# Attention pipeline: attn ring depth, lag between scores and times-v, and the grouping of heads within a step

A Trainium2 kernel in raw Bass, reviewed for correctness before it was run.

## The reference

~~~python
import numpy as np
import jax
import jax.numpy as jnp
def _softmax(x, axis=-1):
    return jax.nn.softmax(x, axis=axis)
def _gelu(x):
    return jax.nn.gelu(x, approximate=True)
def _silu(x):
    return jax.nn.silu(x)
def _sigmoid(x):
    return jax.nn.sigmoid(x)
def _layernorm(x, axis=-1, eps=1e-05):
    m = jnp.mean(x, axis=axis, keepdims=True)
    v = jnp.var(x, axis=axis, keepdims=True)
    return (x - m) / jnp.sqrt(v + eps)
def _scatter_add(tgt, idx, src, axis=0):
    return tgt.at[idx].add(src)
def _segment_sum(src, seg, n):
    return jax.ops.segment_sum(src, seg, n)
kernel_name = 'mk_seq_postln_d1_jaxref_r8_78047f'
def setup_inputs(seed: int=0):
    np.random.seed(seed)
    _w = jnp.asarray
    def _L0_attn_setup():
        import jax, jax.numpy as jnp
        import numpy as np
        D_MODEL = 128
        NUM_HEADS = 16
        HEAD_DIM = D_MODEL // NUM_HEADS
        LN_EPS = 1e-05
        def _layernorm(x, gamma, beta):
            mu = jnp.mean(x, axis=-1, keepdims=True)
            var = jnp.mean(jnp.square(x - mu), axis=-1, keepdims=True)
            return (x - mu) * jax.lax.rsqrt(var + LN_EPS) * gamma + beta
        key = jax.random.key(seed)
        ks = jax.random.split(key, 7)
        B, S, D = (2, 256, D_MODEL)
        x = jax.random.normal(ks[0], (B, S, D), dtype=jnp.float32)
        lim1 = 1.0 / np.sqrt(D)
        W1 = jax.random.uniform(ks[1], (D, 4 * D), minval=-lim1, maxval=lim1, dtype=jnp.float32)
        b1 = jax.random.uniform(ks[2], (4 * D,), minval=-lim1, maxval=lim1, dtype=jnp.float32)
        W2 = jax.random.uniform(ks[3], (D, D), minval=-lim1, maxval=lim1, dtype=jnp.float32)
        b2 = jax.random.uniform(ks[4], (D,), minval=-lim1, maxval=lim1, dtype=jnp.float32)
        gamma = jnp.ones((D,), dtype=jnp.float32)
        beta = jnp.zeros((D,), dtype=jnp.float32)
        return {'x': x, 'W1': W1, 'b1': b1, 'W2': W2, 'b2': b2, 'gamma': gamma, 'beta': beta}
    _L0_attn_in = _L0_attn_setup()
    def _L0_ffn_setup():
        import jax, jax.numpy as jnp
        import numpy as np
        BLOCK = 16
        _GRID = jnp.array([0.0, 0.5, 1.0, 1.5, 2.0, 3.0, 4.0, 6.0], dtype=jnp.float32)
        _MID = jnp.array([0.25, 0.75, 1.25, 1.75, 2.5, 3.5, 5.0], dtype=jnp.float32)
        def fp4_quant_dequant(x):
            shape = x.shape
            xb = x.reshape(shape[:-1] + (shape[-1] // BLOCK, BLOCK))
            scale = jnp.max(jnp.abs(xb), axis=-1, keepdims=True) / 6.0
            scale = jnp.maximum(scale, jnp.float32(1e-12))
            xn = xb / scale
            idx = jnp.searchsorted(_MID, jnp.abs(xn))
            q = _GRID[idx] * jnp.sign(xn) * scale
            return q.reshape(shape)
        def fp4_linear(x, w):
            xq = fp4_quant_dequant(x)
            wq = fp4_quant_dequant(w)
            return jnp.einsum('bsk,nk->bsn', xq, wq)
        key = jax.random.key(seed)
        k1, k2, k3, k4 = jax.random.split(key, 4)
        H, I = (128, 352)
        x = jax.random.normal(k1, (4, 512, H), dtype=jnp.float32)
        w_gate = jax.random.normal(k2, (I, H), dtype=jnp.float32) * 0.02
        w_up = jax.random.normal(k3, (I, H), dtype=jnp.float32) * 0.02
        w_down = jax.random.normal(k4, (H, I), dtype=jnp.float32) * 0.02
        return {'x': x, 'w_gate': w_gate, 'w_up': w_up, 'w_down': w_down}
    _L0_ffn_in = _L0_ffn_setup()
    _d = {'L0_attn_x': _L0_attn_in['x'], 'L0_attn_W1': _L0_attn_in['W1'], 'L0_attn_b1': _L0_attn_in['b1'], 'L0_attn_W2': _L0_attn_in['W2'], 'L0_attn_b2': _L0_attn_in['b2'], 'L0_attn_gamma': _L0_attn_in['gamma'], 'L0_attn_beta': _L0_attn_in['beta'], 'L0_ffn_w_gate': _L0_ffn_in['w_gate'], 'L0_ffn_w_up': _L0_ffn_in['w_up'], 'L0_ffn_w_down': _L0_ffn_in['w_down']}
    _x0 = _d['L0_attn_x']
    _d['L0_attn_x'] = jax.random.normal(jax.random.fold_in(jax.random.key(seed), 1), (1, 2048, 128), dtype=_x0.dtype)
    del _x0
    return _d
def reference(L0_attn_x, L0_attn_W1, L0_attn_b1, L0_attn_W2, L0_attn_b2, L0_attn_gamma, L0_attn_beta, L0_ffn_w_gate, L0_ffn_w_up, L0_ffn_w_down):
    def _L0_attn_ref(x, W1, b1, W2, b2, gamma, beta):
        import jax, jax.numpy as jnp
        import numpy as np
        D_MODEL = 128
        NUM_HEADS = 16
        HEAD_DIM = D_MODEL // NUM_HEADS
        LN_EPS = 1e-05
        def _layernorm(x, gamma, beta):
            mu = jnp.mean(x, axis=-1, keepdims=True)
            var = jnp.mean(jnp.square(x - mu), axis=-1, keepdims=True)
            return (x - mu) * jax.lax.rsqrt(var + LN_EPS) * gamma + beta
        B, S, D = x.shape
        H, Dh = (NUM_HEADS, HEAD_DIM)
        x_proj = jax.nn.silu(x @ W1 + b1)
        u, v, q, k = jnp.split(x_proj, 4, axis=-1)
        qh = q.reshape(B, S, H, Dh)
        kh = k.reshape(B, S, H, Dh)
        vh = v.reshape(B, S, H, Dh)
        scores = jnp.einsum('bqhd,bkhd->bhqk', qh, kh)
        attn = jax.nn.silu(scores) / S
        av = jnp.einsum('bhqk,bkhd->bqhd', attn, vh).reshape(B, S, D)
        y = _layernorm(av * u, gamma, beta) @ W2 + b2
        return y
    def _L0_ffn_ref(x, w_gate, w_up, w_down):
        import jax, jax.numpy as jnp
        import numpy as np
        BLOCK = 16
        _GRID = jnp.array([0.0, 0.5, 1.0, 1.5, 2.0, 3.0, 4.0, 6.0], dtype=jnp.float32)
        _MID = jnp.array([0.25, 0.75, 1.25, 1.75, 2.5, 3.5, 5.0], dtype=jnp.float32)
        def fp4_quant_dequant(x):
            shape = x.shape
            xb = x.reshape(shape[:-1] + (shape[-1] // BLOCK, BLOCK))
            scale = jnp.max(jnp.abs(xb), axis=-1, keepdims=True) / 6.0
            scale = jnp.maximum(scale, jnp.float32(1e-12))
            xn = xb / scale
            idx = jnp.searchsorted(_MID, jnp.abs(xn))
            q = _GRID[idx] * jnp.sign(xn) * scale
            return q.reshape(shape)
        def fp4_linear(x, w):
            xq = fp4_quant_dequant(x)
            wq = fp4_quant_dequant(w)
            return jnp.einsum('bsk,nk->bsn', xq, wq)
        gate = fp4_linear(x, w_gate)
        y = fp4_linear(x, w_up)
        h = jax.nn.silu(gate) * y
        return fp4_linear(h, w_down)
    x = L0_attn_x
    x = _layernorm(x + _L0_attn_ref(x, L0_attn_W1, L0_attn_b1, L0_attn_W2, L0_attn_b2, L0_attn_gamma, L0_attn_beta), axis=-1)
    x = _layernorm(x + _L0_ffn_ref(x, L0_ffn_w_gate, L0_ffn_w_up, L0_ffn_w_down), axis=-1)
    return x
_drawn_inputs = setup_inputs
def setup_inputs(seed=0):
    import zlib
    import numpy as np
    out = dict(_drawn_inputs(seed))
    spreads = {'L0_attn_gamma': (1.0, 0.2), 'L0_attn_beta': (0.0, 0.1)}
    factors = {'L0_ffn_w_gate': 5.591, 'L0_ffn_w_up': 5.341, 'L0_ffn_w_down': 5.36}
    for name, (base, spread) in spreads.items():
        noise = np.random.default_rng([zlib.crc32(name.encode()), seed]).standard_normal(out[name].shape)
        drawn = base * np.exp(spread * noise) if base else spread * noise
        out[name] = jnp.asarray(drawn.astype(out[name].dtype))
    for name, factor in factors.items():
        out[name] = (out[name] * factor).astype(out[name].dtype)
    return out
~~~

## The kernel before

This version passed the check below.

Parts that the change does not touch are left out, as marked.

~~~python
from contextlib import ExitStack
import concourse.bass as bass
from concourse import mybir
F32 = mybir.dt.float32
BF16 = mybir.dt.bfloat16
U32 = mybir.dt.uint32
ALU = mybir.AluOpType
ACT = mybir.ActivationFunctionType
AX_X = mybir.AxisListType.X
P = 128
EPS = 1e-5
BLOCK = 16
FP4_MAX = 6.0
SCALE_MIN = 1e-12
JUST_BELOW = 1.0 - 2.0 ** -22
EXPONENT = 0x7F800000
Q_TERMS = (0, 0, 1, 1, 0, 2)
K_TERMS = (0, 1, 0, 1, 2, 0)
WIDTHS = (256,) * 6 + (128,) * 4
class Count:
    def __init__(self):
        self.n = 0
    def next(self):
        self.n += 1
        return self.n
def build(nc, x, W1, b1, W2, b2, gamma, beta, w_gate, w_up, w_down, out):
    _, S, D = x.shape
    FF = w_gate.shape[0]
    HD = 8
    CH = 512
    NCH = S // CH
    KT = S // P
    TPC = CH // P
    SLOTS = 8
    M = 4
    FEAT = 3
    PARTS = 5
    TERMS = len(Q_TERMS)
    RING = 3
    SB = 3
    LAG = 2
    WARM_UP = 6
    KEEP_WARM = {"y": 5, "xqT": 27, "gate": 2, "hqT": 22, "down": 2}
    FT = [(0, P), (P, P), (2 * P, FF - 2 * P)]
    NBF = FF // BLOCK
    NBD = D // BLOCK
    assert D == P and len(FT) == 3 and sum(WIDTHS) == S
    x_v = x[0].rearrange("(t p) d -> p t d", p=P)
    out_v = out[0].rearrange("(t p) d -> p t d", p=P)
    Q0 = [sum(WIDTHS[:c]) for c in range(len(WIDTHS))]
    STEPS = [(c, g, i) for c, w in enumerate(WIDTHS) for g in range(M * w // CH) for i in range(KT)]
    BEGIN = [STEPS.index((c, 0, 0)) for c in range(len(WIDTHS))] + [len(STEPS)]
    M_ORDER = (0, 2, 1, 3)
    def ms(c, g):
        per = CH // WIDTHS[c]
        return M_ORDER[g * per:(g + 1) * per]
    AV = [6 + c % 2 for c in range(len(WIDTHS))]
    def spare_bank(at):
        return 13 - AV[STEPS[at - LAG][0]] if at >= LAG else 7
    PREP_AT = {1: ("v", 1), 3: ("k", 1280), 6: ("v", 2), 8: ("k", 1792), 10: ("v", 3), 12: ("u", 0),
               14: ("q", 256), 16: ("u", 1), 18: ("q", 512), 20: ("u", 2), 22: ("q", 1024), 24: ("u", 3),
               26: ("q", 1536), 28: ("w2", 0), 30: ("gate", 0), 32: ("up", 0), 33: ("down", 0)}
    TAIL = KT - 1
    WIDE, DENSE = KT - 6, KT - 2
    EVEN = {"y": 3, "xqT": 7, "gate": 9, "up": 11, "hqT": 15, "down": 17}
    ODD = {"y": 18, "xqT": 22, "gate": 24, "up": 26, "hqT": 30, "down": 31}
    TILE_AT = {t: (BEGIN[t // 2 + 1], ODD if t % 2 else EVEN) for t in range(WIDE)}
    for t in range(WIDE, DENSE):
        TILE_AT[t] = (BEGIN[WIDE // 2 + 1] + LAG + 12 * (t - WIDE),
                      {"y": 0, "xqT": 4, "gate": 5, "up": 7, "hqT": 10, "down": 11})
    TILE_AT[DENSE] = (BEGIN[-2] + LAG, {"y": 0, "xqT": 4, "gate": 6, "up": 8, "hqT": 12, "down": 13})
    JOB_AT = {at: (kind, i, None) for at, (kind, i) in PREP_AT.items()}
    for t, (base, offsets) in TILE_AT.items():
        JOB_AT |= {base + d: (kind, 0, t) for kind, d in offsets.items()}
    JOBS = [JOB_AT[at] for at in sorted(JOB_AT)]
    JOB_BANK = [spare_bank(at) for at in sorted(JOB_AT)]
    job_no = {job: k for k, job in enumerate(JOBS)}
    ACT_JOBS = [k for k, (kind, i, tile) in enumerate(JOBS)
                if kind in ("k", "q", "v", "u") or (kind == "gate" and tile is not None)]
    VEC_JOBS = [k for k in range(len(JOBS)) if k not in ACT_JOBS]
    def chunk_of(tile):
        return max(c for c in range(len(WIDTHS)) if Q0[c] <= tile * P)
    UNITS = [("k", 0, 256), ("q", 0, 256), ("k", 256, 512), ("k", 768, 512), ("k", 1280, 512), ("k", 1792, 256),
             ("q", 256, 256), ("q", 512, 512), ("q", 1024, 512), ("q", 1536, 512)]
    unit_no = {unit[:2]: n for n, unit in enumerate(UNITS)}
    with ExitStack() as ctx:
        def sb(name, shape, dt=F32):
            return ctx.enter_context(nc.sbuf_tensor(name, shape, dt))
        def sem(name):
            return ctx.enter_context(nc.semaphore(name))
        ps = ctx.enter_context(nc.psum_tensor("ps", [P, 8, CH], F32))
        ident = sb("ident", [P, P])
        mean_mat = sb("mean_mat", [P, P])
        ones_row = sb("ones_row", [1, P])
        minus_half = sb("minus_half", [P, 1])
        eps_col = sb("eps_col", [P, 1])
        zeros = sb("zeros", [P, CH], BF16)
        table_probe = sb("table_probe", [P, 1])
        x_sb = sb("x_sb", [P, KT, D])
        w1_sb = sb("w1_sb", [D, 4 * D])
        w1_qk = sb("w1_qk", [D, 2, D])
        b1_col = sb("b1_col", [P, 3])
        BV = 3 * 32
        b1v_rows = sb("b1v_rows", [BV, D])
        b1v_resid = sb("b1v_resid", [BV, D])
        b1v_parts = sb("b1v_parts", [BV, 3, D], BF16)
        ones_bf16 = sb("ones_bf16", [BV, P], BF16)
        w2_sb = sb("w2_sb", [D, D])
        b2_row = sb("b2_row", [1, D])
        gamma_col = sb("gamma_col", [P, 1])
        beta_col = sb("beta_col", [P, 1])
        beta_mat = sb("beta_mat", [P, P])
        w2_gamma = sb("w2_gamma", [D, D])
        w2_centred = sb("w2_centred", [D, D])
        y_bias = sb("y_bias", [P, D])
        wgate_n = sb("wgate_n", [P, 3, D])
        wup_n = sb("wup_n", [P, 3, D])
        wdown_n = sb("wdown_n", [P, FF])
        wgate_t = sb("wgate_t", [D, FF])
        wup_t = sb("wup_t", [D, FF])
        wdown_t = sb("wdown_t", [P, 3, D])
        xT = sb("xT", [D, S])
        feat = sb("feat", [P, FEAT, CH])
        parts = sb("parts", [P, PARTS, 3, CH], BF16)
        uT = sb("uT", [P, S])
        v_sb = sb("v_sb", [P, 2, TPC * D])
        v_pad = sb("v_pad", [P, KT, M, D])
        k_stack = sb("k_stack", [P, SLOTS, S], BF16)
        q_stack = sb("q_stack", [P, SLOTS, S], BF16)
        attn = sb("attn", [P, RING, 2, 2, CH])
        zu = sb("zu", [P, CH])
        class Rows:
            def __init__(self, buffers):
                (self.stats, self.mv, self.ve, self.rstd, self.amax, self.scale, self.rscale, self.x1p,
                 self.x1, self.xn, self.magic, self.gate, self.hqT, self.x2) = buffers
        shapes = {"stats": [P, 6], "mv": [P, 3, 2], "ve": [P, 1], "rstd": [P, 3], "amax": [P, NBF],
                  "scale": [P, NBF], "rscale": [P, NBF], "x1p": [P, D], "x1": [P, D],
                  "xn": [P, FF], "magic": [P, FF], "gate": [P, FF], "hqT": [P, 3, P], "x2": [P, D]}
        ROWS = [Rows([sb(f"{name}_{k}", shape) for name, shape in shapes.items()]) for k in "ab"]
        TAIL_ROWS = [ROWS[tile % 2] for tile in range(TAIL, KT)]
        xqT = sb("xqT", [D, 2, P])
        TAIL_SMALL, TAIL_GATE, TAIL_UP = (6, 7), (0, 4), (1, 5)
        x_loaded = [sem(f"x_loaded{n}") for n in range(5)]
        zeros_ready, ident_ready, consts_ready = sem("zeros_ready"), sem("ident_ready"), sem("consts_ready")
        b1_rows_loaded, b1_permuted, b1_made = sem("b1_rows_loaded"), sem("b1_permuted"), sem("b1_made")
        b1_ready = sem("b1_ready")
        b1v_loaded, b1v_ready = sem("b1v_loaded"), sem("b1v_ready")
        w1_kq_loaded, w1_uv_loaded, w1_k_ready = sem("w1_kq_loaded"), sem("w1_uv_loaded"), sem("w1_k_ready")
        w1_q_ready, w_loaded = sem("w1_q_ready"), sem("w_loaded")
        head_mm, head_act = sem("head_mm"), sem("head_act")
        split_done = sem("split_done")
        stack_zeroed, v_zeroed_early, v_zeroed, v_padded = (sem("stack_zeroed"), sem("v_zeroed_early"), sem("v_zeroed"),
                                                            sem("v_padded"))
        stacked = [sem(f"stacked{n}") for n in range(len(UNITS))]
        stacked_by_pool = [sem(f"stacked_by_pool{n}") for n in range(3)]
        scores_ready, attn_ready = sem("scores_ready"), sem("attn_ready")
        av_done, av_taken = sem("av_done"), sem("av_taken")
        job_made, job_by_act, job_by_vec = sem("job_made"), sem("job_by_act"), sem("job_by_vec")
        w2_ready, wq_ready = sem("w2_ready"), sem("wq_ready")
        vec_order, pool_order = sem("vec_order"), sem("pool_order")
        var_ready, rstd_ready = sem("var_ready"), sem("rstd_ready")
        xq_ready, hq_ready = sem("xq_ready"), sem("hq_ready")
        tail_y, tail_xqT, tail_xqT_copied = sem("tail_y"), sem("tail_xqT"), sem("tail_xqT_copied")
        tail_gate, tail_silu, tail_up = sem("tail_gate"), sem("tail_silu"), sem("tail_up")
        tail_hqT, tail_hqT_copied, tail_down = sem("tail_hqT"), sem("tail_hqT_copied"), sem("tail_down")
        x2_ready, out_written = sem("x2_ready"), [sem(f"out_written{k}") for k in "ab"]
        HEAD = [("xT", 0, 256, 0), ("k", 0, 256, 1), ("q", 0, 256, 2), ("xT", 256, 512, 3), ("xT", 768, 512, 4),
                ("k", 256, 512, 5), ("xT", 1280, 512, 7), ("xT", 1792, 256, 0), ("v", 0, 512, 6),
                ("k", 768, 512, 7)]
        head_last = {job[3]: n for n, job in enumerate(HEAD)}
        head_no = {job[:2]: n for n, job in enumerate(HEAD)}
        X_LOADS = [(job[1], job[2]) for job in HEAD if job[0] == "xT"]
        xT_all = max(n for n, job in enumerate(HEAD) if job[0] == "xT") + 1
        W_LOADS = 9
        block = ctx.enter_context(nc.Block())
        b1_rows, b1_rows_by_feature = ROWS[1].gate[0:4, 0:D], ROWS[1].magic[0:4, 0:D]
        def zero_rows(eng, n):
            kind, start, w = UNITS[n]
            to = k_stack if kind == "k" else q_stack
            for t in range(TERMS, HD):
                eng.dma_start(to[t::8, :, start:start + w], zeros[:, 0:w]).then_inc(stacked[n], 16)
        def stack(eng, n, chosen=range(TERMS), by_pool=False):
            done = stacked_by_pool[n] if by_pool else stacked[n]
            kind, start, w = UNITS[n]
            to, terms = (k_stack, K_TERMS) if kind == "k" else (q_stack, Q_TERMS)
            for part in range(3):
                eng.wait_ge(split_done, 3 * n + part + 1)
                for t in (t for t in chosen if terms[t] == part):
                    eng.dma_start(to[t::8, :, start:start + w], parts[:, n % PARTS, part, 0:w]).then_inc(done, 16)
        SHARES = [((0, 1, 4), (2, 5, 3)), ((0, 2, 5), (1, 4, 3)), ((0, 1, 4), (2, 5, 3))]
        BY_DMA = [len(SHARES[0][0]), len(SHARES[1][0]), len(SHARES[2][0]) + HD - TERMS]
        def wait_stack(eng, n):
            if n < len(SHARES):
                eng.wait_ge(stacked[n], 16 * BY_DMA[n])
                eng.wait_ge(stacked_by_pool[n], 16 * len(SHARES[n][1]))
            else:
                eng.wait_ge(stacked[n], 16 * HD)
# ... lines 198 to 200 left out
        def load_x(sp, n):
            tiles = slice(X_LOADS[n][0] // P, (X_LOADS[n][0] + X_LOADS[n][1]) // P)
            sp.dma_start(x_sb[:, tiles, :], x_v[:, tiles, :]).then_inc(x_loaded[n], 16)
        @block.sync
        def _(sp):
# ... lines 206 to 209 left out
            sp.wait_ge(zeros_ready, 1)
            for n in range(3, len(X_LOADS)):
                load_x(sp, n)
            zero_rows(sp, unit_no[("k", 256)])
# ... lines 214 to 216 left out
            for start in (768, 1280, 1792):
                zero_rows(sp, unit_no[("k", start)])
                stack(sp, unit_no[("k", start)])
            for n in range(unit_no[("q", 256)], len(UNITS)):
                zero_rows(sp, n)
                stack(sp, n)
# ... lines 223 to 228 left out
        def _(pool):
# ... lines 230 to 234 left out
            pool.affine_select(out=ident[:, :], in_=ident[:, :], compare_op=ALU.not_equal, fill=1.0,
                               base=0, pattern=[[-1, P]], channel_multiplier=1).then_inc(ident_ready, 1)
            pool.memset(v_pad[:, 0:TPC, :, :], 0.0).then_inc(v_zeroed_early, 1)
            pool.memset(ones_row[:, :], 1.0)
            pool.memset(mean_mat[:, :], 1.0 / D)
            pool.memset(minus_half[:, :], -0.5)
            pool.memset(eps_col[:, :], EPS)
            pool.memset(beta_mat[:, :], 1.0).then_inc(consts_ready, 1)
            pool.wait_ge(b1v_loaded, 3 * 16)
            link(pool.tensor_copy(b1v_parts[:, 0, :], b1v_rows[:, :]))
            link(pool.tensor_tensor(b1v_resid[:, :], b1v_rows[:, :], b1v_parts[:, 0, :], ALU.subtract))
            link(pool.tensor_copy(b1v_parts[:, 1, :], b1v_resid[:, :]))
            link(pool.tensor_tensor(b1v_parts[:, 2, :], b1v_resid[:, :], b1v_parts[:, 1, :], ALU.subtract))
            link(pool.tensor_copy(b1v_parts[32:33, 0, :], b1v_parts[32:33, 1, :]))
            pool.tensor_copy(b1v_parts[64:65, 0, :], b1v_parts[64:65, 2, :]).then_inc(b1v_ready, 1)
            pool.wait_ge(stack_zeroed, 2)
            for n in range(3):
                stack(pool, n, SHARES[n][1], by_pool=True)
            def pad_v(c):
                if c:
                    pool.wait_ge(v_zeroed, c)
                else:
                    pool.wait_ge(v_zeroed_early, 1)
                if ("v", c * CH) in head_no:
                    pool.wait_ge(head_act, head_no[("v", c * CH)] + 1)
                else:
                    pool.wait_ge(job_by_act, ACT_JOBS.index(job_no[("v", c, None)]) + 1)
                for m in range(M):
                    src = v_sb[:, c % 2, :].rearrange("p (t j n) -> p t j n", t=TPC, j=4)
                    to = v_pad[:, c * TPC:(c + 1) * TPC, m, :].rearrange("p t (j n) -> p t j n", j=4)
                    cols = slice(m * HD, (m + 1) * HD)
                    last = pool.tensor_copy(to[:, :, :, cols], src[:, :, :, cols])
                last.then_inc(v_padded, 1)
            pad_v(0)
            loads = [(w2_sb[:, :], W2), (gamma_col[:, :], gamma.rearrange("(p a) -> p a", a=1)),
                     (beta_col[:, :], beta.rearrange("(p a) -> p a", a=1)),
                     (b2_row[:, :], b2.rearrange("(a n) -> a n", a=1))]
            for to, w in ((wgate_n, w_gate), (wup_n, w_up)):
                loads += [(to[:, 0:2, :], w[0:2 * P, :].rearrange("(t p) d -> p t d", p=P)),
                          (to[0:FT[2][1], 2, :], w[2 * P:FF, :])]
            loads.append((wdown_n[:, :], w_down))
            assert len(loads) == W_LOADS
            with nc.allow_non_contiguous_dma(reason="gamma and beta onto partitions"):
                for to, frm in loads:
                    pool.dma_start(to, frm).then_inc(w_loaded, 16)
            pad_v(1)
            pad_v(2)
            pad_v(3)
            var_no = Count()
            def rstd(r, which):
                pool.wait_ge(var_ready, var_no.next())
                link(pool.tensor_tensor(r.ve[:, :], r.mv[:, which, 1:2], eps_col[:, :], ALU.add))
                pool.tensor_tensor(r.rstd[:, which:which + 1], r.ve[:, :], minus_half[:, :],
                                   ALU.pow).then_inc(rstd_ready, 1)
            for tile in range(TAIL):
                for which in range(3):
                    rstd(ROWS[tile % 2], which)
            for which in range(3):
                rstd(ROWS[TAIL % 2], which)
        @block.tensor
        def _(pe):
            def mm(to, lhsT, rhs, start=True, stop=True):
                return pe.matmul(to, lhsT, rhs, start=start, stop=stop, skip_group_check=True)
            def columns(n, strips):
                step = 32 if strips else n
                return [slice(a, min(a + step, n)) for a in range(0, n, step)]
            def mm_rows(bank, a, lhsT, rhs, n, m=P, strips=True, **kw):
                for rows in columns(m, strips):
                    last = mm(ps[rows, bank, a:a + n], lhsT[:, rows], rhs, **kw)
                return last
            def turn(bank, a, src, n, m=P):
                return pe.transpose(ps[0:m, bank, a:a + n], src[:, 0:m], ident[0:n, 0:n])
            def turn_in_strips(bank, a, src):
                return mm_rows(bank, a, src, ident[:, :], P)
            def project(bank, kind, start, w, strips=True):
                weights = {"u": w1_sb[:, 0:D], "q": w1_qk[:, 0, :], "k": w1_qk[:, 1, :]}[kind]
                return mm_rows(bank, 0, weights, xT[:, start:start + w], w, strips=strips)
            def project_v(bank, c, strips=True):
                for i in range(TPC):
                    t = (c * TPC + i) * P
                    mm_rows(bank, i * P, xT[:, t:t + P], w1_sb[:, D:2 * D], P, strips=strips, start=(i == 0), stop=False)
                return mm_rows(bank, 0, ones_bf16, b1v_parts[:, 0:1, :].broadcast_to([BV, TPC, D]), CH, strips=strips,
                               start=False)
            pe.wait_ge(zeros_ready, 1)
            for _ in range(WARM_UP):
                mm(ps[:, 7, :], zeros[:, 0:P], zeros[:, :])
            pe.wait_ge(ident_ready, 1)
            before = {}
            for n, (kind, start, w, bank) in enumerate(HEAD):
                if bank in before:
                    pe.wait_ge(head_act, before[bank] + 1)
                before[bank] = n
                if kind == "xT":
                    pe.wait_ge(x_loaded[X_LOADS.index((start, w))], 16)
                    for i in range(w // P):
                        last = pe.transpose(ps[:, bank, i * P:(i + 1) * P], x_sb[:, start // P + i, :], ident[:, :])
                else:
                    pe.wait_ge(head_act, max(k for k, job in enumerate(HEAD)
                                             if job[0] == "xT" and job[1] < start + w) + 1)
                    if kind == "v":
                        pe.wait_ge(b1_ready, 1)
                        pe.wait_ge(b1v_ready, 1)
                        pe.wait_ge(w1_uv_loaded, 16)
                        last = project_v(bank, start // CH, strips=False)
                    else:
                        pe.wait_ge(w1_k_ready if kind == "k" else w1_q_ready, 1)
                        last = project(bank, kind, start, w, strips=False)
                last.then_inc(head_mm, 1)
                if n == 0:
                    pe.wait_ge(b1_permuted, 1)
                    mm(ps[:, 6, 0:1], b1_rows, ident[0:4, 0:1])
                    mm(ps[:, 6, 1:3], b1_rows_by_feature, ident[0:4, 2:4]).then_inc(b1_made, 1)
                    mm(ps[:, 7, 0:256], zeros[:, 0:P], zeros[:, 0:256])
            pe.wait_ge(head_act, xT_all)
            def wait_stacked(c, g, i):
                if c == g == 0 and ("k", i * P) in unit_no:
                    wait_stack(pe, unit_no[("k", i * P)])
                if g == i == 0 and ("q", Q0[c]) in unit_no:
                    wait_stack(pe, unit_no[("q", Q0[c])])
            def scores(at):
                c, g, i = STEPS[at]
                w = WIDTHS[c]
                wait_stacked(c, g, i)
                for a in range(2):
                    n = 2 * at + a
                    bank = 2 * (n % SB)
                    if n >= SB:
                        pe.wait_ge(attn_ready, n - SB + 1)
                    else:
                        pe.wait_ge(head_act, max(head_last[bank], head_last[bank + 1]) + 1)
                    for k, m in enumerate(ms(c, g)):
                        for half in range(2):
                            rows = slice(64 * half, 64 * half + 64)
                            last = mm(ps[:, bank + half, k * w:(k + 1) * w],
                                      k_stack[rows, M * a + m, i * P:(i + 1) * P],
                                      q_stack[rows, M * a + m, Q0[c]:Q0[c] + w])
                    last.then_inc(scores_ready, 1)
            def times_v(at):
                c, g, i = STEPS[at]
                w = WIDTHS[c]
                pe.wait_ge(attn_ready, 2 * (at + 1))
                if c == g == 0 and i % TPC == 0:
                    pe.wait_ge(v_padded, i // TPC + 1)
                if g == i == 0:
                    wait_spare(AV[c], at + LAG)
                for k, m in enumerate(ms(c, g)):
                    for a in range(2):
                        for half in range(2):
                            cols = slice(32 * (2 * half + a), 32 * (2 * half + a) + 32)
                            last = mm(ps[cols, AV[c], 0:w], v_pad[:, i, m, cols],
                                      attn[:, at % RING, a, half, k * w:(k + 1) * w],
                                      start=(m == M_ORDER[0] and i == 0), stop=(m == M_ORDER[-1] and i == KT - 1))
                last.then_inc(av_done, 1)
            def wait_job(k):
                if k in ACT_JOBS:
                    pe.wait_ge(job_by_act, ACT_JOBS.index(k) + 1)
                else:
                    pe.wait_ge(job_by_vec, VEC_JOBS.index(k) + 1)
            def wait_spare(bank, at):
                ks = [k for k, (a, b) in enumerate(zip(sorted(JOB_AT), JOB_BANK)) if b == bank and a < at]
                if ks:
                    wait_job(ks[-1])
                else:
                    pe.wait_ge(head_act, head_last[bank] + 1)
            def job(at):
                kind, i, tile = JOB_AT[at]
                k = job_no[(kind, i, tile)]
                bank = JOB_BANK[k]
                if k:
                    wait_job(k - 1)
                else:
                    pe.wait_ge(head_act, head_last[bank] + 1)
                if at >= BEGIN[1] + LAG:
                    pe.wait_ge(av_taken, STEPS[at - LAG][0])
                if tile is not None:
                    last = behind(kind, tile, bank)
                elif kind == "u":
                    last = project(bank, kind, i * CH, CH)
                elif kind in ("q", "k"):
                    last = project(bank, *UNITS[unit_no[(kind, i)]])
                elif kind == "v":
                    last = project_v(bank, i)
                elif kind == "w2":
                    pe.wait_ge(consts_ready, 1)
                    pe.wait_ge(w2_ready, 1)
                    mm_rows(bank, 0, mean_mat, w2_gamma[:, :], D)
                    mm_rows(bank, D, beta_mat, w2_sb[:, :], D, stop=False)
                    last = mm_rows(bank, D, ones_row, b2_row[:, :], D, start=False)
                elif kind == "down":
                    pe.wait_ge(wq_ready, 3)
                    for t, (f0, fn) in enumerate(FT):
                        last = turn(bank, t * P, wdown_n[:, f0:f0 + fn], P, fn)
                else:
                    pe.wait_ge(wq_ready, 1 if kind == "gate" else 2)
                    src = wgate_n if kind == "gate" else wup_n
                    for t, (f0, fn) in enumerate(FT):
                        last = turn(bank, f0, src[0:fn, t, :], fn)
                last.then_inc(job_made, 1)
            def y_of(tile, small, off):
                c = chunk_of(tile)
                z = zu[:, tile * P - Q0[c]:(tile + 1) * P - Q0[c]]
                turn_in_strips(small, off, z)
                return mm_rows(small, off + P, z, w2_centred[:, :], P)
            def hqT_of(r, bank):
                for t, (f0, fn) in enumerate(FT):
                    last = turn(bank, t * P, r.xn[:, f0:f0 + fn], P, fn)
                return last
            def down_of(r, small, off):
                for t, (f0, fn) in enumerate(FT):
                    last = mm_rows(small, off, r.hqT[0:fn, t, :], wdown_t[0:fn, t, :], D, start=(t == 0), stop=(t == 2))
                return last
            def behind(kind, tile, bank):
                r = ROWS[tile % 2]
                if kind == "y":
                    return y_of(tile, bank, 0)
                if kind == "xqT":
                    pe.wait_ge(xq_ready, tile + 1)
                    return turn_in_strips(bank, 0, r.xn[:, 0:D])
                if kind == "gate":
                    return mm_rows(bank, 0, xqT[:, tile % 2, :], wgate_t[:, :], FF)
                if kind == "up":
                    return mm_rows(bank, 0, xqT[:, tile % 2, :], wup_t[:, :], FF)
                if kind == "hqT":
                    pe.wait_ge(hq_ready, tile + 1)
                    return hqT_of(r, bank)
                return down_of(r, bank, 0)
            for at in range(len(STEPS)):
                scores(at)
                if at >= LAG:
                    times_v(at - LAG)
                if at in JOB_AT:
                    job(at)
            for at in range(len(STEPS) - LAG, len(STEPS)):
                times_v(at)
            def keep_warm(piece):
                for _ in range(KEEP_WARM.get(piece, 0)):
                    mm(ps[:, 2, :], zeros[:, 0:P], zeros[:, :])
            keep_warm("y")
            pe.wait_ge(av_taken, len(WIDTHS))
            for i in range(KT - TAIL):
                y_of(TAIL + i, TAIL_SMALL[i], 0).then_inc(tail_y, 1)
            keep_warm("xqT")
            for i, r in enumerate(TAIL_ROWS):
                pe.wait_ge(xq_ready, TAIL + i + 1)
                pe.transpose(ps[:, TAIL_SMALL[i], 0:P], r.xn[:, 0:D], ident[:, :]).then_inc(tail_xqT, 1)
            keep_warm("gate")
            for i in range(KT - TAIL):
                pe.wait_ge(tail_xqT_copied, i + 1)
                mm(ps[:, TAIL_GATE[i], 0:FF], xqT[:, i, :], wgate_t[:, :]).then_inc(tail_gate, 1)
            for i in range(KT - TAIL):
                mm(ps[:, TAIL_UP[i], 0:FF], xqT[:, i, :], wup_t[:, :]).then_inc(tail_up, 1)
            keep_warm("hqT")
            for i, r in enumerate(TAIL_ROWS):
                pe.wait_ge(hq_ready, TAIL + i + 1)
                hqT_of(r, TAIL_GATE[i]).then_inc(tail_hqT, 1)
            keep_warm("down")
            for i, r in enumerate(TAIL_ROWS):
                pe.wait_ge(tail_hqT_copied, i + 1)
                down_of(r, TAIL_SMALL[i], 0).then_inc(tail_down, 1)
        @block.scalar
        def _(act):
            def silu(to, frm, **kw):
                return act.activation(to, frm, ACT.Silu, **kw)
            act.dma_start(w1_sb[:, 2 * D:4 * D], W1[:, 2 * D:4 * D]).then_inc(w1_kq_loaded, 16)
            act.wait_ge(zeros_ready, 2)
            for part in range(3):
                act.dma_start(b1v_rows[32 * part:32 * part + 1, :],
                              b1[D:2 * D].rearrange("(a n) -> a n", a=1)).then_inc(b1v_loaded, 16)
            act.dma_start(w1_sb[:, 0:2 * D], W1[:, 0:2 * D]).then_inc(w1_uv_loaded, 16)
            silu(table_probe[:, :], zeros[:, 0:1])
            def project(kind, c, bank):
                if kind == "v":
                    if c >= 2:
                        act.wait_ge(v_padded, c - 1)
                    return silu(v_sb[:, c % 2, :], ps[:, bank, :])
                if kind == "u":
                    return silu(uT[:, c * CH:(c + 1) * CH], ps[:, bank, :], bias=b1_col[:, 0:1])
                n = unit_no[(kind, c)]
                w = UNITS[n][2]
                if n >= FEAT:
                    act.wait_ge(split_done, 3 * (n - FEAT + 1))
                return silu(feat[:, n % FEAT, 0:w], ps[:, bank, 0:w],
                            bias=b1_col[:, 1:2] if kind == "q" else b1_col[:, 2:3])
            for n, (kind, start, w, bank) in enumerate(HEAD):
                act.wait_ge(head_mm, n + 1)
                if kind == "xT":
# ... lines 521 to 529 left out
            def job(at):
# ... lines 531 to 537 left out
                else:
                    silu(ROWS[tile % 2].gate[:, :], ps[:, JOB_BANK[k], 0:FF]).then_inc(job_by_act, 1)
            for at in range(len(STEPS)):
                for a in range(2):
                    n = 2 * at + a
                    act.wait_ge(scores_ready, n + 1)
                    if a == 0 and at >= RING:
                        act.wait_ge(av_done, at - RING + 1)
                    b = 2 * (n % SB)
                    silu(attn[:, at % RING, a, :, :], ps[:, b:b + 2, :]).then_inc(attn_ready, 1)
                    if a == 0 and at - 1 in JOB_AT:
                        job(at - 1)
            for i in range(KT - TAIL):
                act.wait_ge(tail_xqT, i + 1)
                act.activation(xqT[:, i, :], ps[:, TAIL_SMALL[i], 0:P], ACT.Copy).then_inc(tail_xqT_copied, 1)
            for i, r in enumerate(TAIL_ROWS):
                act.wait_ge(tail_gate, i + 1)
                silu(r.gate[:, :], ps[:, TAIL_GATE[i], 0:FF]).then_inc(tail_silu, 1)
            for i, r in enumerate(TAIL_ROWS):
                act.wait_ge(tail_hqT, i + 1)
                fn = FT[2][1]
# ... lines 559 to 562 left out
        def _(dve):
# ... lines 564 to 624 left out
            def take_av(c):
# ... lines 626 to 630 left out
                dve.scalar_tensor_tensor(out=zu[:, 0:w], in0=ps[:, AV[c], 0:w], scalar=1.0 / S,
                                         in1=uT[:, Q0[c]:Q0[c] + w], op0=ALU.mult, op1=ALU.mult).then_inc(av_taken, 1)
            def statistics(src, which, r):
                dve.bn_stats(r.stats[:, :], src)
# ... lines 635 to 639 left out
            def y_plus_x(r, y, tile):
                dve.wait_ge(rstd_ready, rstd_no.next())
                return dve.scalar_tensor_tensor(out=r.x1p[:, :], in0=y, scalar=r.rstd[:, 0:1],
                                                in1=x_sb[:, tile, :], op0=ALU.mult, op1=ALU.add)
            def quantised_x(rows):
                tensors = []
                for r in rows:
                    dve.wait_ge(rstd_ready, rstd_no.next())
                    link(normalise(r.x1p[:, :], r.x1[:, :], 1, r))
                    tensors.append(Blocks(r.x1[:, :].rearrange("p (b k) -> p b k", k=BLOCK),
                                          r.xn[:, 0:D].rearrange("p (b k) -> p b k", k=BLOCK), P, NBD, r))
                fp4(tensors, xq_ready)
            def quantised_h(rows):
                fp4([Blocks(r.gate[:, :].rearrange("p (b k) -> p b k", k=BLOCK),
                            r.xn[:, :].rearrange("p (b k) -> p b k", k=BLOCK), P, NBF, r) for r in rows], hq_ready)
            def finish(tile):
                r = ROWS[tile % 2]
# ... lines 657 to 692 left out
            dve.memset(b1v_rows[:, :], 0.0).then_inc(zeros_ready, 1)
            dve.memset(k_stack[:, :, 0:256], 0.0).then_inc(stack_zeroed, 1)
            dve.memset(q_stack[:, :, 0:256], 0.0).then_inc(stack_zeroed, 1)
            dve.memset(ones_bf16[:, :], 1.0)
            dve.wait_ge(b1_rows_loaded, 16)
# ... lines 698 to 745 left out
            dve.tensor_copy(wdown_t[0:fn, 2, :], ps[0:fn, bank, 2 * P:3 * P]).then_inc(job_by_vec, 1)
            for at in range(BEGIN[1], len(STEPS)):
                if at - LAG in BEGIN:
                    take_av(BEGIN.index(at - LAG) - 1)
                kind, _, tile = JOB_AT.get(at, (None, None, None))
                if tile is None:
# ... lines 752 to 760 left out
                elif kind == "down":
                    to_out(tile)
            take_av(len(WIDTHS) - 1)
            for i, r in enumerate(TAIL_ROWS):
                dve.wait_ge(tail_y, i + 1)
                statistics(ps[:, TAIL_SMALL[i], 0:P], 0, r)
            for i, r in enumerate(TAIL_ROWS):
                link(y_plus_x(r, ps[:, TAIL_SMALL[i], P:2 * P], TAIL + i))
                statistics(r.x1p[:, :], 1, r)
            quantised_x(TAIL_ROWS)
            for i, r in enumerate(TAIL_ROWS):
                dve.wait_ge(tail_silu, i + 1)
                dve.wait_ge(tail_up, i + 1)
                link(dve.tensor_tensor(r.gate[:, :], r.gate[:, :], ps[:, TAIL_UP[i], 0:FF], ALU.mult))
            quantised_h(TAIL_ROWS)
            for i, r in enumerate(TAIL_ROWS):
                dve.wait_ge(tail_down, i + 1)
                link(dve.tensor_tensor(r.x1p[:, :], ps[:, TAIL_SMALL[i], 0:D], r.x1[:, :], ALU.add))
# ... lines 779 to 781 left out
_INS = ["L0_attn_x", "L0_attn_W1", "L0_attn_b1", "L0_attn_W2", "L0_attn_b2", "L0_attn_gamma", "L0_attn_beta",
        "L0_ffn_w_gate", "L0_ffn_w_up", "L0_ffn_w_down"]
def kernel(**inputs):
# ... lines 785 to 789 left out
    for name in _INS:
        a = np.ascontiguousarray(inputs[name])
        arrays[f"in_{name}"] = a
        args.append(nc.dram_tensor(f"in_{name}", a.shape, mybir.dt.from_np(a.dtype), kind="ExternalInput").ap())
    shape = inputs["L0_attn_x"].shape
    out = nc.dram_tensor("out", shape, F32, kind="ExternalOutput").ap()
# ... lines 796 to 799 left out
~~~

## The change

The change shortens the software pipeline between the score matmuls, the Silu on the scalar engine and the value matmuls. The value matmuls now trail the scores by one step, so two `attn` slots suffice. Each half-step now holds both `b` halves of a subset of the `m` values. `times_v` can therefore start on the first half as soon as its Silu is done, while the second is still being computed.

~~~diff
--- before.py
+++ after.py
@@ -35,11 +35,11 @@
     M = 4
     FEAT = 3
     PARTS = 5
     TERMS = len(Q_TERMS)
-    RING = 3
+    RING = 2
     SB = 3
-    LAG = 2
+    LAG = 1
     WARM_UP = 6
     KEEP_WARM = {"y": 5, "xqT": 27, "gate": 2, "hqT": 22, "down": 2}
     FT = [(0, P), (P, P), (2 * P, FF - 2 * P)]
     NBF = FF // BLOCK
@@ -53,8 +53,11 @@
     M_ORDER = (0, 2, 1, 3)
     def ms(c, g):
         per = CH // WIDTHS[c]
         return M_ORDER[g * per:(g + 1) * per]
+    def group(c, g, a):
+        some = ms(c, g)
+        return [(m, b) for m in some[a * len(some) // 2:(a + 1) * len(some) // 2] for b in range(2)]
     AV = [6 + c % 2 for c in range(len(WIDTHS))]
     def spare_bank(at):
         return 13 - AV[STEPS[at - LAG][0]] if at >= LAG else 7
     PREP_AT = {1: ("v", 1), 3: ("k", 1280), 6: ("v", 2), 8: ("k", 1792), 10: ("v", 3), 12: ("u", 0),
@@ -361,27 +364,27 @@
                     if n >= SB:
                         pe.wait_ge(attn_ready, n - SB + 1)
                     else:
                         pe.wait_ge(head_act, max(head_last[bank], head_last[bank + 1]) + 1)
-                    for k, m in enumerate(ms(c, g)):
+                    for k, (m, b) in enumerate(group(c, g, a)):
                         for half in range(2):
                             rows = slice(64 * half, 64 * half + 64)
                             last = mm(ps[:, bank + half, k * w:(k + 1) * w],
-                                      k_stack[rows, M * a + m, i * P:(i + 1) * P],
-                                      q_stack[rows, M * a + m, Q0[c]:Q0[c] + w])
+                                      k_stack[rows, M * b + m, i * P:(i + 1) * P],
+                                      q_stack[rows, M * b + m, Q0[c]:Q0[c] + w])
                     last.then_inc(scores_ready, 1)
             def times_v(at):
                 c, g, i = STEPS[at]
                 w = WIDTHS[c]
-                pe.wait_ge(attn_ready, 2 * (at + 1))
                 if c == g == 0 and i % TPC == 0:
                     pe.wait_ge(v_padded, i // TPC + 1)
                 if g == i == 0:
                     wait_spare(AV[c], at + LAG)
-                for k, m in enumerate(ms(c, g)):
-                    for a in range(2):
+                for a in range(2):
+                    pe.wait_ge(attn_ready, 2 * at + a + 1)
+                    for k, (m, b) in enumerate(group(c, g, a)):
                         for half in range(2):
-                            cols = slice(32 * (2 * half + a), 32 * (2 * half + a) + 32)
+                            cols = slice(32 * (2 * half + b), 32 * (2 * half + b) + 32)
                             last = mm(ps[cols, AV[c], 0:w], v_pad[:, i, m, cols],
                                       attn[:, at % RING, a, half, k * w:(k + 1) * w],
                                       start=(m == M_ORDER[0] and i == 0), stop=(m == M_ORDER[-1] and i == KT - 1))
                 last.then_inc(av_done, 1)
~~~

## The check

The check is the build for the chip, then a run in the instruction-level simulator with its race detector on. The run must end, and the outputs must be finite and agree with the reference within bounds. The ways it can end:

A. it passes
B. a data race: two accesses to the same memory (SBUF, PSUM or DRAM) that nothing orders, a PSUM bank conflict among them
C. a semaphore race: a wait that different increments can meet, or an increment or clear that is not ordered with a wait and can change what the wait sees
D. deadlock or hang: instructions wait on each other for ever, whether the build finds the cycle, the simulator stops, or the run times out
E. NaN or inf turns up in an output or on the way
F. wrong values: finite, but they differ from the reference by more than the check allows
G. a read of memory that was never written or still holds another tile's data, or an access out of bounds
H. the build refuses the kernel: no space, an operand or instruction that the hardware rules do not allow, or a check of the builder such as low-precision accumulation
I. the chip stops the program with an error

## The review, before the run

**Regrouping of heads.** For `w=256`, `ms` gives two values, so `group(c, g, a)` gives one `m` times two `b`, which is 2 × 256 = 512 columns. For `w=128` it gives two `m` times two `b`, which is 4 × 128 = 512. Scores and `times_v` enumerate the same list, so `k*w`, slot `M*b+m` and `cols = 32*(2*half+b)` agree. Every (m, b, half) is visited once per key tile. Safe.

**Accumulation flags.** The first matmul into each of the four column quadrants of `AV[c]` is `m == M_ORDER[0]`, `i == 0`, in `a=0` of `g=0`. Each quadrant therefore gets one start, before any other matmul of that chunk. The last is `m=3`, `i=15`. Safe.

**Score banks.** `pe.wait_ge(attn_ready, n - SB + 1)` is unchanged, and half-step n reuses the banks of n-3. The two row halves still go to different banks. Safe.

**attn ring.** ACT at step `at` waits `av_done >= at-1`, so `times_v(at-2)` has completed before slot `at%2` is rewritten. PE issues `times_v(at-2)` in iteration at-1, ahead of `scores(at)`, so there is no cycle here. The per-half wait `2 * at + a + 1` names exactly the Silu that is read. Safe.

**v_pad.** `times_v(4)`, `(8)` and `(12)` now run in iterations 5, 9 and 13. The v jobs at 1, 6 and 10 are taken by ACT at steps 2, 7 and 11, so `v_padded` can still arrive.

**Tile schedule.** With `BEGIN = 0, 32, …, 192, 208, 224, 240, 256`, the dense tiles start at 193, 205, 217 and 229, and tile 14 at 241. Their `y` jobs follow the `take_av` of their chunk, and `zu` is not overwritten before its last use. The last `down` is at 254. Safe.

**Preparation jobs against the lag.** This place deserves the least trust. `PREP_AT` holds absolute steps, ending in `32: ("up", 0), 33: ("down", 0)`, while bank choice and waits depend on `LAG`.

- Before the change, job 33 had `STEPS[31][0] = 0`, so it used spare bank 7. Since 33 < `BEGIN[1] + LAG` = 34, it skipped the `av_taken` wait.
- After the change, `spare_bank(33)` sees `STEPS[32][0] = 1`. `AV[1]` is 7, so the spare bank is 6, which holds chunk 0's finished accumulation.
- The condition `if at >= BEGIN[1] + LAG:` is now 33 >= 33, so PE executes `pe.wait_ge(av_taken, 1)` before the `wdown` transposes.

`av_taken` is raised only in `take_av`. In the vector program, `take_av(0)` comes from `if at - LAG in BEGIN:` inside `for at in range(BEGIN[1], len(STEPS))`, at at=33.

Directly before that loop, at the same indentation, stands `dve.tensor_copy(wdown_t[0:fn, 2, :], ps[0:fn, bank, 2 * P:3 * P]).then_inc(job_by_vec, 1)`. This copy consumes the `("down", 0, None)` job. Its wait is among the lines left out, but it must wait for that job's `job_made`, or the earlier version would have raced.

An earlier `take_av(0)` in the omitted lines is ruled out by counting. The loop makes nine calls, for chunks 0 to 8, and the tail makes the tenth. That matches `pe.wait_ge(av_taken, len(WIDTHS))`, and an extra call would have been wrong before the change too.

The cycle is therefore closed. PE in `job(33)` waits for `av_taken >= 1`. The vector engine waits for `job_made` of that same job before it can reach `take_av(0)`. ACT then runs out of scores and stops as well.

Everything before step 33 runs: `up` at 32 still uses bank 7, and `times_v(32)` waits for its copy through `wait_spare(7, 33)`. No race or unwritten read was found earlier that would fire first. The `av_taken` wait itself keeps bank 6 from being overwritten, so the failure is a stall and not corrupted data.

**Numerics.** Only the order of fp32 sums could change, and per quadrant it remains `M_ORDER`.

Chances: A 4%, B 3%, C 1%, D 89%, E 0.5%, F 1%, G 0.5%, H 0.5%, I 0.5%.

Forecast: D

## The result

The version deadlocked.

~~~text
DeadlockException: Deadlock detected!
simulate(): machine quiescent with 21 timeline(s) still parked — deadlock:
  core 0 I-1345: parked on SemWait { wait: SyncWait { sync_type: semaphore, id: 142, ant_name: Some("av_taken"), wait_mode: sem_ge_imm, wait_value: Some(1), wait_reg: None }, receive_overhead_ns: 12 }
  core 0 I-158: parked on SemWait { wait: SyncWait { sync_type: semaphore, id: 163, ant_name: Some("x2_ready"), wait_mode: sem_ge_imm, wait_value: Some(1), wait_reg: None }, receive_overhead_ns: 0 }
  core 0 I-269: parked on SemWait { wait: SyncWait { sync_type: semaphore, id: 150, ant_name: Some("var_ready"), wait_mode: sem_ge_imm, wait_value: Some(1), wait_reg: None }, receive_overhead_ns: 35 }
  core 0 I-271: parked on DeviceAcquire { device: Engine { engine: Pool, component: WAIT_STAGE }, role: OTHER, parts: DeviceParts { mask: 65535, mode: 0 } }
  core 0 I-273: parked on DeviceAcquire { device: Engine { engine: Pool, component: WAIT_STAGE }, role: OTHER, parts: DeviceParts { mask: 65535, mode: 0 } }
  core 0 I-275: parked on DeviceAcquire { device: Engine { engine: Pool, component: WAIT_STAGE }, role: OTHER, parts: DeviceParts { mask: 65535, mode: 0 } }
  core 0 I-277: parked on DeviceAcquire { device: Engine { engine: Pool, component: WAIT_STAGE }, role: OTHER, parts: DeviceParts { mask: 65535, mode: 0 } }
  core 0 I-279: parked on DeviceAcquire { device: Engine { engine: Pool, component: WAIT_STAGE }, role: OTHER, parts: DeviceParts { mask: 65535, mode: 0 } }
  core 0 I-281: parked on DeviceAcquire { device: Engine { engine: Pool, component: WAIT_STAGE }, role: OTHER, parts: DeviceParts { mask: 65535, mode: 0 } }
  core 0 I-283: parked on DeviceAcquire { device: Engine { engine: Pool, component: WAIT_STAGE }, role: OTHER, parts: DeviceParts { mask: 65535, mode: 0 } }
  core 0 I-285: parked on DeviceAcquire { device: Engine { engine: Pool, component: WAIT_STAGE }, role: OTHER, parts: DeviceParts { mask: 65535, mode: 0 } }
  core 0 I-293: parked on DeviceAcquire { device: Engine { engine: Pool, component: ISSUE_QUEUE }, role: OTHER, parts: DeviceParts { mask: 65535, mode: 0 } }
  core 0 I-7894: parked on SemWait { wait: SyncWait { sync_type: semaphore, id: 139, ant_name: Some("scores_ready"), wait_mode: sem_ge_imm, wait_value: Some(69), wait_reg: None }, receive_overhead_ns: 4 }
  core 0 I-9245: parked on SemWait { wait: SyncWait { sync_type: semaphore, id: 143, ant_name: Some("job_made"), wait_mode: sem_ge_imm, wait_value: Some(17), wait_reg: None }, receive_overhead_ns:
~~~

## The repair

A later version passed the same check. Against the failing version:

~~~diff
--- before.py
+++ after.py
@@ -56,19 +56,19 @@
         return M_ORDER[g * per:(g + 1) * per]
     def group(c, g, a):
         some = ms(c, g)
         return [(m, b) for m in some[a * len(some) // 2:(a + 1) * len(some) // 2] for b in range(2)]
     AV = [6 + c % 2 for c in range(len(WIDTHS))]
     def spare_bank(at):
         return 13 - AV[STEPS[at - LAG][0]] if at >= LAG else 7
     PREP_AT = {1: ("v", 1), 3: ("k", 1280), 6: ("v", 2), 8: ("k", 1792), 10: ("v", 3), 12: ("u", 0),
                14: ("q", 256), 16: ("u", 1), 18: ("q", 512), 20: ("u", 2), 22: ("q", 1024), 24: ("u", 3),
-               26: ("q", 1536), 28: ("w2", 0), 30: ("gate", 0), 32: ("up", 0), 33: ("down", 0)}
+               26: ("q", 1536), 28: ("w2", 0), 30: ("gate", 0), 31: ("up", 0), 32: ("down", 0)}
     TAIL = KT - 1
     WIDE, DENSE = KT - 6, KT - 2
     EVEN = {"y": 3, "xqT": 7, "gate": 9, "up": 11, "hqT": 15, "down": 17}
     ODD = {"y": 18, "xqT": 22, "gate": 24, "up": 26, "hqT": 30, "down": 31}
     TILE_AT = {t: (BEGIN[t // 2 + 1], ODD if t % 2 else EVEN) for t in range(WIDE)}
     for t in range(WIDE, DENSE):
         TILE_AT[t] = (BEGIN[WIDE // 2 + 1] + LAG + 12 * (t - WIDE),
                       {"y": 0, "xqT": 4, "gate": 5, "up": 7, "hqT": 10, "down": 11})
     TILE_AT[DENSE] = (BEGIN[-2] + LAG, {"y": 0, "xqT": 4, "gate": 6, "up": 8, "hqT": 12, "down": 13})
~~~

## Why

**The fault.** `LAG = 1` moves, among others, two rules that depend on the lag. The absolute schedule in `PREP_AT`, ending `32: ("up", 0), 33: ("down", 0)`, stays where it was.

`BEGIN[1]` is 32, because a chunk of width 256 has two groups of 16 key tiles. With the old lag, the guard `if at >= BEGIN[1] + LAG:` began at step 34, so the job at 33 skipped it. With the new lag it begins at 33, and the job at 33 executes `pe.wait_ge(av_taken, STEPS[at - LAG][0])`. `STEPS[32][0]` is 1, so the wait is for `av_taken >= 1`.

The bank moves as well. `spare_bank(33)` was 13 - `AV[0]` = 7 and becomes 13 - `AV[1]` = 6. Bank 6 holds chunk 0's finished sum.

**Code order.**

- Tensor engine, iteration 33: `scores(33)`, `times_v(32)`, then `job(33)`. Inside the job, `wait_job(15)` comes first, then the `av_taken` wait, then the `wdown_n` transposes, and last `last.then_inc(job_made, 1)`.
- Vector engine: the copies of the transposed `wdown` into `wdown_t`, the last of them `dve.tensor_copy(wdown_t[0:fn, 2, :], ...)`, stand before `for at in range(BEGIN[1], len(STEPS)):`. Only inside that loop, when `at - LAG` is 32, that is at 33, comes `take_av(0)`, which raises `av_taken`.

The tensor engine therefore waits for an increment that the vector engine issues after the `wdown` copies. The vector engine waits for the job whose increment stands after the tensor engine's own wait.

**The message fits these numbers.** `PREP_AT` has 17 entries and the first tile job is at 35, so `("down", 0)` is the 17th job. The parked wait for `job_made` has value 17. The parked wait for `av_taken` has value 1.

`scores_ready` at 69 is half-step 68, the first of step 34. The scalar engine has used all 68 half-steps of steps 0 to 33. The parked waits on `var_ready` and `x2_ready`, and the Pool instructions held in its wait stage and issue queue, are consequences: no tile has been started.

**The repair.** It moves `down` to 32 and `up` to 31.

- Moving `down` removes the fault. At 32 the guard is 32 >= 33, false, so there is no `av_taken` wait. `spare_bank(32)` uses `STEPS[31][0]` = 0 and returns bank 7, which holds no live sum yet.
- Moving `up` only frees step 32, since the dictionary holds one job per step. `up` used bank 7 before and after.

This is a cure. The guard stays in force for every later job. Bank 7 is handed over by `wait_spare(AV[c], at + LAG)`: in iteration 33, `times_v(32)` looks for the last job on bank 7 before step 33. It finds `down` at 32 and waits for the vector engine's copy. The last preparation job again sits at `BEGIN[1] + LAG - 1`, as it did with lag 2.

Skipping the wait at step 33 instead would only trade the fault: the transposes would overwrite bank 6 before `take_av(0)` reads it, since that call stands after the copies that wait for the transposes (not run).

`RING = 2`, `group`, the regrouped loops and the per-half `attn_ready` wait are untouched by the repair, and the repaired version passed with them.

**Not settled.** The line that waits for `job_made` to reach 17 is left out above, so placing it on the vector engine rests on the `wdown_t` copy. The message names no engine for the semaphore waits, and it is cut short.

## On a chip

Yes: by the code, the two engines would wait for each other for ever on a chip too, since no other printed line raises `av_taken` or makes the 17th job. The Trainium skill, "Debugging Trainium Hangs", lists unsatisfiable semaphore waits among the causes of kernel hangs and says the run ends in an execution timeout. No chip run is shown.

## The review in hindsight

The review was right in both letter and cause. The deciding step was to evaluate the lag-dependent guard at the one scheduled step on its edge: "The condition `if at >= BEGIN[1] + LAG:` is now 33 >= 33". It then looked up where `av_taken` is raised and compared that with the place of the `wdown_t` copy in the vector program.

Two further steps closed the argument. Counting `take_av` calls, nine in the loop and one in the tail against `len(WIDTHS)`, ruled out an earlier call in the omitted lines. Noting that the wait itself protects bank 6 separated a stall from wrong values.

The prediction that the scalar engine runs out of scores is borne out by the parked wait for 69. Its clearance of the ring, the score banks, the accumulation flags and the grouping is supported by the repaired version, which passed with all of them. No real flaw stands out.

## What to carry to other kernels

When a pipeline constant such as a lag changes, list every place that uses it, then every schedule written in absolute step numbers, and evaluate each guard at the steps on its edge. Where a guard newly switches on a wait, find the increment that satisfies it and check whether the engine that issues it must first pass a wait for work the waiter has not yet released. Check as well which bank each job gets under the new constant, because a moved edge can hand a job a bank that still holds a live sum.
